# A transformer layer with causal attention and a gated feed-forward network

A Trainium2 kernel in raw Bass, and a series of changes to it. Each change is traced through the code, then its result is given.

The kernel runs 32 sequences of 256 tokens as 16 pairs, and every engine walks the same `SCHEDULE` of steps in software-pipelined slots that mix stages of neighbouring pairs. In an "s" step PE writes the scores of two heads into two banks of `ps`: columns 0:256 hold queries 128–255 against all keys, and columns 256:384 hold queries 0–127 against keys 0–127. VectorE adds the mask `causal`, takes row maxima into `m32`, and in "max" splits the negated maxima into two parts in `mhl`; PE transposes these and SP copies them into rows 28 and 29 of each 32-row group of `qs`, so that the "st" step recomputes the scores with the maximum subtracted. GPSIMD zeroes the keys after each query in `pt`, and a column of ones in `vst` yields the row sums. Each `Signal` is a semaphore with a fixed number of increments per pair, and waits name exact counts of it.

## The inputs

The reference program's inputs, by name, type and shape:

~~~text
L0_attn_x: float32 [32, 256, 128]
L0_attn_Wq: float32 [128, 128]
L0_attn_bq: float32 [128]
L0_attn_Wk: float32 [128, 128]
L0_attn_bk: float32 [128]
L0_attn_Wv: float32 [128, 128]
L0_attn_bv: float32 [128]
L0_attn_Wo: float32 [128, 128]
L0_attn_bo: float32 [128]
L0_ffn_w1_w: float32 [512, 128]
L0_ffn_w1_s: float32 [512]
L0_ffn_w2_w: float32 [512, 128]
L0_ffn_w2_s: float32 [512]
L0_ffn_h1_w: float32 [512, 512]
L0_ffn_h1_s: float32 [512]
L0_ffn_h2_w: float32 [512, 512]
L0_ffn_h2_s: float32 [512]
L0_ffn_w3_w: float32 [128, 512]
L0_ffn_w3_s: float32 [128]
~~~

## The kernel

This version passes the check below. Parts that the changes do not touch are left out, as marked.

~~~python
from contextlib import ExitStack
import numpy as np
import concourse.bass as bass
from concourse import mybir
F32 = mybir.dt.float32
F32R = mybir.dt.float32r
BF16 = mybir.dt.bfloat16
I32 = mybir.dt.int32
ALU = mybir.AluOpType
ACT = mybir.ActivationFunctionType
AX_X = mybir.AxisListType.X
P = 128
B, T, D = 32, 256, 128
H, HD = 16, 8
FF = 512
KT = FF // P
PAIRS = B // 2
TOK = 2 * T
TT = TOK // P
U, C = 4, 4
BIG = -(2.0 ** 100)
LOWEST = -3.0e38
EPS = 1e-5
ROW_DATA, ROW_MAX, ROWS = 4, 28, 30
Q_PARTS, K_PARTS = "hlh", "hhl"
AFTER_S = {
    0: [("gu", 0), ("pv", 1, 3)], 1: [("gu", 1), ("araw", 1), ("ghi", 0)], 2: [("gu", 2), ("atr", 1), ("anorm", 1), ("ghi", 1)],
    3: [("gu", 3), ("ghi", 2)], 4: [("atT", 1), ("ghi", 3), ("table", "gelu")],
    5: [("wo",), ("h", 1, 0)], 6: [("h", 1, 1), ("qx",)], 7: [("h", 1, 2), ("qq",)],
    8: [("h", 1, 3)], 9: [("mT", 0), ("qhi",), ("qstack",)], 10: [("h", 2, 0), ("zt", 1), ("lnstat", 1), ("rstd", 1)],
    11: [("h", 2, 1)], 12: [("lnnorm", 1), ("h", 2, 2)], 13: [("h", 2, 3)], 14: [("qk",), ("table", "exp")],
}
AFTER_ST = {
    0: [("w3",)], 1: [("mT", 1), ("res2",)], 2: [("khi",), ("kstack",), ("qv",)], 4: [("zt", 2), ("lnstat", 2)], 5: [("rstd", 2)],
    6: [("x1t",)], 7: [("lnnorm", 2)], 8: [("xload",), ("x1split",)], 11: [("araw", 0)], 13: [("atr", 0), ("anorm", 0)],
    15: [("atT", 0), ("table", "silu")],
}
HP = H // 2
def make_schedule():
    steps = []
    for n in range(2 * HP):
        steps.append(("s", n // HP, n % HP))
        if n % HP == HP - 1:
            steps.append(("max", n // HP))
        steps += AFTER_S.get(n, [])
    for n in range(2 * HP):
        steps.append(("st", n // HP, n % HP))
        steps.append(("sel", n // HP, n % HP))
        if n % 2 == 1:
            g = n // 2 - 2
            if g >= 0:
                steps.append(("pv", g // U, g % U))
            if g == 2 * U - 3:
                steps.append(("pv", 1, U - 2))
        steps += AFTER_ST.get(n, [])
    return steps
SCHEDULE = make_schedule()
STAGE_L = [("pv", 1, 3), ("araw", 1), ("atr", 1), ("anorm", 1), ("atT", 1),
           ("wo",), ("zt", 1), ("lnstat", 1), ("rstd", 1), ("lnnorm", 1), ("x1t",), ("x1split",)]
PAIR_OF_STAGE = {"Q": 1, "A": 0, "L": -1, "F": -2, "X": 2, "T": 0}
def stage_of(s):
    if s in STAGE_L:
        return "L"
    if s[0] in ("qx", "qq", "qhi", "qstack", "qk", "khi", "kstack", "qv"):
        return "Q"
    if s[0] in ("gu", "ghi", "h", "w3", "res2", "zt", "lnstat", "rstd", "lnnorm"):
        return "F"
    return {"xload": "X", "table": "T"}.get(s[0], "A")
F_UNITS = [(n, m) for m in range(KT) for n in ("g", "u")] + [
    ("h", i, m) for i in (1, 2) for m in range(KT)] + [("w3",), ("zt", 2)]
F_BY_ACT = [u for u in F_UNITS if u[0] in "gh"]
ONE_KINDS = ("qx", "qq", "qk", "qv", "mT", "atr", "atT", "wo", "zt", "x1t")
TABLES = [s for s in SCHEDULE if s[0] == "table"]
ONE_UNITS = [s for s in SCHEDULE if s[0] in ONE_KINDS and s != ("zt", 2)]
def build_layer(nc, x, wq, wk, wv, wo, vecs, bv, w1, w2, h1, h2, w3, qrows, krows, out):
    ctx = ExitStack()
    with ctx:
        def sb(name, shape, dt=F32):
            return ctx.enter_context(nc.sbuf_tensor(name, shape, dt))
        def sem(name):
            return ctx.enter_context(nc.semaphore(name))
        class Signal:
            def __init__(self, name, per, unit=1):
                self.sem, self.per, self.unit = sem(name), per, unit
            def wait(self, eng, pair, k=None):
                v = (pair * self.per + (self.per if k is None else k)) * self.unit
                if isinstance(v, int) and v <= 0:
                    return
                eng.wait_ge(self.sem, v)
        wq_sb, wk_sb = sb("wq_sb", [P, D]), sb("wk_sb", [P, D])
        wv_sb, wo_sb = sb("wv_sb", [P, D]), sb("wo_sb", [P, D])
        vec_sb = sb("vec_sb", [P, 4 + 4 * KT])
        bq_scaled = sb("bq_scaled", [P, 1])
        bv_sb = sb("bv_sb", [P, D])
        ident = sb("ident", [P, P])
        causal = sb("causal", [P, T], BF16)
        neg_half = sb("neg_half", [P, TT])
        ones_col = sb("ones_col", [P, 1])
        SPLIT = (("w1", FF), ("w2", FF), ("h1", KT * FF), ("h2", KT * FF), ("w3", KT * D))
        w_hi = {n: sb(n + "_hi", [P, c], F32R) for n, c in SPLIT}
        w_lo = {n: sb(n + "_lo", [P, c], F32R) for n, c in SPLIT}
        lo_max = sb("lo_max", [P, sum(c for _, c in SPLIT) // FF])
        lo_all = sb("lo_all", [P, 1])
        lo_flag = sb("lo_flag", [1, 1])
        table_in, table_out = sb("table_in", [1, 1]), sb("table_out", [1, 1])
        x_tok = sb("x_tok", [P, TT, D])
        xT = [sb(f"xT{i}", [P, TOK]) for i in range(2)]
        qk32 = [sb("q32", [P, TOK]), sb("k32", [P, TOK])]
        qk_hi = [sb("q_hi", [P, TOK], F32R), sb("k_hi", [P, TOK], F32R)]
        qk_lo = [sb("q_lo", [P, TOK], F32R), sb("k_lo", [P, TOK], F32R)]
        qs = [sb(f"qs{i}", [P, U, TOK], F32R) for i in range(2)]
        ks = [sb(f"ks{i}", [P, U, TOK], F32R) for i in range(2)]
        vst = [sb(f"vst{i}", [P, TT, U, C, 32]) for i in range(2)]
        m32 = sb("m32", [P, 2, C, U])
        mhl = sb("mhl", [P, 2, C, 2, U])
        mT_sb = sb("mT_sb", [32, T], F32R)
        pt = [sb(f"pt{i}", [P, C, 3 * P]) for i in range(U)]
        raw = sb("raw", [P, TOK])
        rT = sb("rT", [P, 4, P])
        rec = sb("rec", [P, 4, C, 2])
        attn = sb("attn", [P, 2, D])
        attT = sb("attT", [P, TOK])
        zT = [sb(f"zT{i}", [P, TOK]) for i in (1, 2)]
        st6 = [sb(f"st6_{i}", [P, TT, 6]) for i in (1, 2)]
        mv = [sb(f"mv{i}", [P, TT, 2]) for i in (1, 2)]
        ve = [sb(f"ve{i}", [P, TT]) for i in (1, 2)]
        rstd = [sb(f"rstd{i}", [P, TT]) for i in (1, 2)]
        x1 = sb("x1", [P, TT, D])
        x1T = [sb(f"x1T{i}", [P, TOK]) for i in range(2)]
# ... lines 130 to 135 left out
        ps = ctx.enter_context(nc.psum_tensor("ps", [P, 8, TOK], F32))
        SCORE, FB, PVB, ONE = ((0, 1), (2, 3)), (4, 5), 6, 7
        LN_BANK = (ONE, FB[1])
# ... lines 139 to 141 left out
        bq_ready = sem("bq_ready")
        pool_const, vst_zero = sem("pool_const"), sem("vst_zero")
        rows_done = sem("rows_done")
        split_hi, split_lo, split_mx = sem("split_hi"), sem("split_lo"), sem("split_mx")
        lo_summed, lo_product, flag_ready = sem("lo_summed"), sem("lo_product"), sem("flag_ready")
        x_loaded = Signal("x_loaded", 1, 16)
        q_full = Signal("q_full", 4)
        xT_ready = Signal("xT_ready", 1)
        qk32_ready = Signal("qk32_ready", 2)
        qkhi_ready = Signal("qkhi_ready", 2)
        qklo_ready = Signal("qklo_ready", 2)
        v_ready = Signal("v_ready", 2)
        stacked = Signal("stacked", 24, 16)
        s_full = Signal("s_full", 2 * HP)
        s_free = Signal("s_free", 2 * HP)
        m_step = Signal("m_step", 4)
        mT_full = Signal("mT_full", 2)
        mT_ready = Signal("mT_ready", 2)
        m_sent = Signal("m_sent", 8, 16)
        t_full = Signal("t_full", 2 * HP)
        t_free = Signal("t_free", 2 * HP)
        masked = Signal("masked", 2 * HP)
        pv_done = Signal("pv_done", 8)
        raw_ready = Signal("raw_ready", 2)
        at_full = Signal("at_full", 4)
        rT_ready = Signal("rT_ready", 2)
        rec_ready = Signal("rec_ready", 2)
        attn_ready = Signal("attn_ready", 8)
        attT_ready = Signal("attT_ready", 2)
        l_full = Signal("l_full", 3)
        e_full = Signal("e_full", 2)
# ... lines 173 to 194 left out
        def wait_one(eng, s, t, stages, before):
            uses = [(v, t - 1) for v in ONE_UNITS if stage_of(v) in before]
            uses += [(v, t) for v in ONE_UNITS[:ONE_UNITS.index(s)] if stage_of(v) in stages]
            if uses:
                v, of = uses[-1]
                signal, k = one_read[v]
                signal.wait(eng, of + PAIR_OF_STAGE[stage_of(v)], k)
        def wait_score_banks(eng, n, pair):
            if n < 2:
                t_free.wait(eng, pair - 1, n - 2 + 2 * HP + 1)
            elif n < 2 * HP + 2:
                s_free.wait(eng, pair, n - 1)
            else:
                t_free.wait(eng, pair, n - 2 * HP - 1)
# ... lines 209 to 221 left out
        def first_slot(slot):
            slot(-1, 1, "QX", "")
        def later_slots(eng, slot):
            full = "ALQFX"
            slot(0, 0, "AQX", "QX")
            slot(1, 1, "ALQX", "AQX")
            slot(2, 0, full, "ALQX")
            slot(3, 1, full, full)
            with eng.Fori(0, (PAIRS - 6) // 2) as i:
                slot(2 * i + 4, 0, full, full)
                slot(2 * i + 5, 1, full, full)
            slot(PAIRS - 2, 0, "ALQF", full)
            slot(PAIRS - 1, 1, "ALF", "ALQF")
            slot(PAIRS, 0, "LF", "ALF")
            slot(PAIRS + 1, 1, "F", "LF")
        def steps(t, par, stages):
            for s in SCHEDULE:
                stage = stage_of(s)
                if stage in stages or stage == "T":
                    d = PAIR_OF_STAGE[stage]
                    yield s, t + d, (par + d) % 2
# ... lines 243 to 247 left out
        steps_passed = {n: sem("passed_" + n) for n in ("sp", "dve", "pool")}
        def carry(eng, name):
            eng.sem_inc(steps_passed[name], 1)
        block = ctx.enter_context(nc.Block())
        @block.sync
        def _(sp):
            def load_x(q):
                sp.dma_start(x_tok[:], x[q]).then_inc(x_loaded.sem, 16)
            load_x(0)
            for dst, src in ((wq_sb, wq), (vec_sb, vecs), (wk_sb, wk), (wv_sb, wv)):
                sp.dma_start(dst[:], src).then_inc(proj_in, 16)
            sp.dma_start(bv_sb[:], bv.broadcast_to([P, D])).then_inc(proj_in, 16)
            for i, src in enumerate((qrows, krows)):
                sp.dma_start(sg[:, i, :], src).then_inc(rows_in, 16)
            sp.dma_start(wo_sb[:], wo).then_inc(ffn_in, 16)
            src = {"w1": w1, "w2": w2, "h1": h1, "h2": h2, "w3": w3}
            for name, cols, buf in staged:
                sp.dma_start(buf, src[name][:, cols]).then_inc(ffn_in, 16)
            sp.wait_ge(rows_done, ROWS_DONE)
            def slot(t, par, stages, before):
                for s, q, p in steps(t, par, stages):
                    kind = s[0]
                    if kind == "xload":
                        q_full.wait(sp, q - 1, 1)
                        carry(sp, "sp")
                        load_x(q)
                    elif kind in ("qstack", "kstack"):
                        w = ("qstack", "kstack").index(kind)
                        stack = (qs, ks)[w][p]
                        t_full.wait(sp, q - 2)
                        carry(sp, "sp")
                        qklo_ready.wait(sp, q, w + 1)
                        carry(sp, "sp")
                        for part, letter in enumerate((Q_PARTS, K_PARTS)[w]):
                            src = (qk_hi if letter == "h" else qk_lo)[w]
                            for c in range(C):
                                r = 32 * c + ROW_DATA + HD * part
                                sp.dma_start(stack[r:r + HD, :, :].bitcast(F32),
                                             src[32 * c:32 * c + 32, :].bitcast(F32)
                                             ).then_inc(stacked.sem, 16)
                    elif kind == "mT":
                        b = s[1]
                        mT_ready.wait(sp, q, b + 1)
                        carry(sp, "sp")
                        for c in range(C):
                            r = 32 * c + ROW_MAX
                            sp.dma_start(qs[p][r:r + 2, :, b * T:(b + 1) * T].bitcast(F32),
                                         mT_sb[8 * c:8 * c + 8, :].bitcast(F32)).then_inc(m_sent.sem, 16)
                    elif kind == "lnnorm" and s[1] == 2:
                        ln_part[1].wait(sp, q)
                        carry(sp, "sp")
                        sp.dma_start(out[q], o_tok[:]).then_inc(stored.sem, 16)
            first_slot(slot)
            later_slots(sp, slot)
            stored.wait(sp, PAIRS - 1)
        @block.tensor
        def _(pe):
            def slot_program(split_weights):
                def ff_group(acc, name, col, hi, lo, wait_hi, wait_lo):
                    n = len(col)
                    for k in range(n):
                        wait_hi(k)
                        pe.matmul(acc, w_hi[name][:, col[k]:col[k] + P], hi(k), start=(k == 0), stop=False)
                        if split_weights:
                            pe.matmul(acc, w_lo[name][:, col[k]:col[k] + P], hi(k),
                                      start=False, stop=False)
                    for k in range(n):
                        wait_lo(k)
                        last = pe.matmul(acc, w_hi[name][:, col[k]:col[k] + P], lo(k),
                                         start=False, stop=(k == n - 1))
                    return last
                def slot(t, par, stages, before):
                    for s, q, p in steps(t, par, stages):
# ... lines 321 to 323 left out
                        if kind == "qx":
                            x_loaded.wait(pe, q)
                            for j in range(TT):
                                last = pe.transpose(ps[:, ONE, j * P:(j + 1) * P], x_tok[:, j, :], ident[:])
                            last.then_inc(q_full.sem, 1)
                        elif kind in ("qq", "qk"):
                            w = ("qq", "qk").index(kind)
                            xT_ready.wait(pe, q)
                            pe.matmul(ps[:, ONE, :], (wq_sb, wk_sb)[w][:], xT[p][:],
                                      start=True, stop=True).then_inc(q_full.sem, 1)
                        elif kind == "qv":
                            for j in range(TT):
                                last = pe.matmul(ps[:, ONE, j * P:(j + 1) * P], xT[p][:, j * P:(j + 1) * P],
                                                 wv_sb[:], start=True, stop=True)
                            last.then_inc(q_full.sem, 1)
                        elif kind == "s":
                            _, b, n = s
                            u, banks = n // 2, SCORE[n % 2]
                            if (b, n) == (0, 0):
                                stacked.wait(pe, q)
                            wait_score_banks(pe, HP * b + n, q)
                            heads = []
                            for e, bank in enumerate(banks):
                                c = 2 * (n % 2) + e
                                rows = slice(32 * c, 32 * c + ROW_MAX)
                                heads.append((bank, qs[p][rows, u, b * T:(b + 1) * T],
                                              ks[p][rows, u, b * T:(b + 1) * T]))
                            for bank, qr, kr in heads:
                                pe.matmul(ps[:, bank, 0:T], qr[:, P:T], kr, start=True, stop=False,
                                          skip_group_check=True)
                            for bank, qr, kr in heads:
                                last = pe.matmul(ps[:, bank, T:T + P], qr[:, 0:P], kr[:, 0:P], start=False,
                                                 stop=True, skip_group_check=True)
                            last.then_inc(s_full.sem, 1)
                        elif kind == "mT":
                            b = s[1]
                            m_step.wait(pe, q, 2 * b + 2)
                            for it in range(2):
                                last = pe.transpose(ps[0:32, ONE, it * P:(it + 1) * P],
                                                    mhl[:, it].rearrange("p c a u -> p (c a u)"), ident[:])
                            last.then_inc(mT_full.sem, 1)
                        elif kind == "st":
                            _, b, n = s
                            u, banks = n // 2, SCORE[n % 2]
                            if n == 0:
                                m_sent.wait(pe, q, 4 * b + 4)
                            wait_score_banks(pe, 2 * HP + HP * b + n, q)
                            for e, bank in enumerate(banks):
                                c = 2 * (n % 2) + e
                                qr = qs[p][32 * c:32 * c + ROWS, u, b * T:(b + 1) * T]
                                kr = ks[p][32 * c:32 * c + ROWS, u, b * T:(b + 1) * T]
                                pe.matmul(ps[:, bank, 0:P], kr[:, P:T], qr[:, P:T], start=True, stop=False,
                                          skip_group_check=True)
                                last = pe.matmul(ps[:, bank, P:P + T], kr[:, 0:P], qr, start=False,
                                                 stop=True, skip_group_check=True)
                            last.then_inc(t_full.sem, 1)
                        elif kind == "pv":
# ... lines 381 to 388 left out
                            for kb in (0, 1):
                                for c in range(C):
                                    acc = ps[32 * c:32 * c + 32, PVB, o + P * kb:o + T]
                                    pr = pt[u][:, c, P:P + T] if kb == 0 else pt[u][:, c, 0:P]
                                    last = pe.matmul(acc, vst[p][:, 2 * b + kb, u, c, :], pr,
                                                     start=(kb == 0 and not odd), stop=(kb == 1 and odd == 1),
                                                     skip_group_check=True)
                            last.then_inc(pv_done.sem, 1)
                        elif kind == "atr":
                            raw_ready.wait(pe, q, s[1] + 1)
                            for j in range(4):
                                last = pe.transpose(ps[:, ONE, j * P:(j + 1) * P], raw[:, j * P:(j + 1) * P],
                                                    ident[:])
                            last.then_inc(at_full.sem, 1)
                        elif kind == "atT":
                            attn_ready.wait(pe, q, 4 * s[1] + 4)
                            for j in range(2):
                                last = pe.transpose(ps[:, ONE, j * P:(j + 1) * P], attn[:, j, :], ident[:])
                            last.then_inc(at_full.sem, 1)
                        elif kind == "wo":
                            attT_ready.wait(pe, q)
                            pe.matmul(ps[:, ONE, :], wo_sb[:], attT[:], start=True, stop=True
                                      ).then_inc(l_full.sem, 1)
                        elif kind == "zt":
# ... lines 413 to 437 left out
                            def wait_hi(k):
                                if m == 0 and layer == 1:
                                    h0hi_ready.wait(pe, q, k + 1)
                                elif m == 0:
                                    hhi_ready.wait(pe, q, k + 1)
                            def wait_lo(k):
                                if m == 0:
                                    hlo_ready.wait(pe, q, KT * (layer - 1) + k + 1)
# ... lines 446 to 456 left out
                return slot
            pe.wait_ge(pool_const, POOL_CONSTS)
            pe.wait_ge(proj_in, 16 * PROJ_LOADS)
            first_slot(slot_program(split_weights=False))
            pe.wait_ge(lo_summed, 1)
            v_ready.wait(pe, 0)
            pe.matmul(ps[0:1, ONE, 0:1], lo_all[:], ones_col[:], start=True, stop=True).then_inc(lo_product, 1)
            pe.wait_ge(flag_ready, 1)
            flag = pe.value_load(lo_flag[0:1, 0:1].bitcast(I32))
# ... lines 466 to 470 left out
        def _(act):
            act.wait_ge(proj_in, 16 * PROJ_LOADS)
            nc.scalar.mul(bq_scaled[:], vec_sb[:, 0:1], float(HD) ** -0.5).then_inc(bq_ready, 1)
            act.wait_ge(bq_ready, 1)
            act.wait_ge(pool_const, POOL_CONSTS)
            def slot(t, par, stages, before):
                for s, q, p in steps(t, par, stages):
# ... lines 478 to 552 left out
            act.wait_ge(ffn_in, 16 * (1 + len(staged)))
            for name, cols, buf in staged:
                nc.scalar.copy(w_hi[name][:, cols], buf).then_inc(split_hi, 1)
            later_slots(act, slot)
        @block.vector
        def _(dve):
            dve.wait_ge(rows_in, 32)
            for i in range(2):
                for w, stack in enumerate((qs[i], ks[i])):
                    for u in range(U):
                        nc.vector.tensor_copy(stack[:, u, :], sg[:, w, :]).then_inc(rows_done, 1)
            dve.wait_ge(vst_zero, 2)
            for i in range(2):
                for odd in range(2):
                    for j in range(TT):
                        nc.vector.memset(vst[i][:, j, odd::2, :, 16 * odd + HD:16 * odd + HD + 1],
                                         1.0).then_inc(rows_done, 1)
            dve.wait_ge(rows_done, ROWS_DONE)
            dve.wait_ge(proj_in, 16 * PROJ_LOADS)
            dve.wait_ge(pool_const, POOL_CONSTS)
            def slot(t, par, stages, before):
                for s, q, p in steps(t, par, stages):
                    kind = s[0]
                    if kind in ("qhi", "khi"):
                        w = ("qhi", "khi").index(kind)
                        qk32_ready.wait(dve, q, w + 1)
                        stacked.wait(dve, q - 1)
                        nc.vector.tensor_copy(qk_hi[w][:], qk32[w][:]).then_inc(qkhi_ready.sem, 1)
                        qkhi_ready.wait(dve, q, w + 1)
                        nc.vector.tensor_tensor(qk_lo[w][:], qk32[w][:], qk_hi[w][:].bitcast(F32),
                                                ALU.subtract).then_inc(qklo_ready.sem, 1)
                    elif kind == "qv":
                        q_full.wait(dve, q, 4)
                        pv_done.wait(dve, q - 2)
                        pv = ps[:, ONE, :].rearrange("p (j v e c d) -> p j v e c d", j=TT, v=2, e=2, c=C)
                        bb = bv_sb[:].rearrange("p (j v e c d) -> p j v e c d", j=1, v=2, e=2, c=C)
                        vv = vst[p][:].rearrange("p j (v e) c d -> p j v e c d", e=2)
                        for odd in range(2):
                            nc.vector.tensor_tensor(
                                vv[:, :, :, odd, :, 16 * odd:16 * odd + HD],
                                pv[:, :, :, odd],
                                bb[:, :, :, odd].broadcast_to([P, TT, 2, C, HD]),
                                ALU.add).then_inc(v_ready.sem, 1)
                    elif kind == "s":
                        _, b, n = s
                        u, c = n // 2, 2 * (n % 2)
                        first, last = SCORE[n % 2]
                        s_full.wait(dve, q, HP * b + n + 1)
                        if n == 0:
                            m_step.wait(dve, q, 2 * b)
                        carry(dve, "dve")
                        for e, bank in enumerate((first, last)):
                            for it, cols, mask in ((1, slice(0, T), causal[:]), (0, slice(T, T + P), causal[:, P:T])):
                                part = nc.vector.tensor_tensor_reduce(
                                    ps[:, bank, cols], ps[:, bank, cols], mask, 1.0, LOWEST,
                                    ALU.add, ALU.max, m32[:, it, c + e, u:u + 1])
                        part.then_inc(s_free.sem, 1)
                    elif kind == "max":
                        b = s[1]
                        s_free.wait(dve, q, HP * (b + 1))
                        mT_full.wait(dve, q, b)
                        nc.vector.tensor_scalar(mhl[:, :, :, 0].bitcast(F32R), m32[:], -1.0, None,
                                                ALU.mult).then_inc(m_step.sem, 1)
                        m_step.wait(dve, q, 2 * b + 1)
                        for it in range(2):
                            last = nc.vector.scalar_tensor_tensor(
                                out=mhl[:, it, :, 1], in0=m32[:, it], scalar=-1.0,
                                in1=mhl[:, it, :, 0], op0=ALU.mult, op1=ALU.subtract)
                        last.then_inc(m_step.sem, 1)
                    elif kind == "mT":
                        b = s[1]
                        mT_full.wait(dve, q, b + 1)
                        m_sent.wait(dve, q, 4 * b)
                        nc.vector.tensor_copy(mT_sb[:], ps[0:32, ONE, 0:T]).then_inc(mT_ready.sem, 1)
                    elif s == ("araw", 0):
                        pv_done.wait(dve, q, 4)
                        at_full.wait(dve, q - 1, 3)
                        nc.vector.tensor_copy(raw[:], ps[:, PVB, :]).then_inc(raw_ready.sem, 1)
                    elif kind == "anorm":
                        b = s[1]
                        rT_ready.wait(dve, q, b + 1)
                        rv = rT[:].rearrange("p a (c e k) -> p a c e k", c=C, e=2)
                        nc.vector.reciprocal(rec[:], rv[:, :, :, :, HD]).then_inc(rec_ready.sem, 1)
                        rec_ready.wait(dve, q, b + 1)
                        at_full.wait(dve, q, 2 * b)
                        for half in range(2):
                            for it in range(2):
                                a = 2 * half + it
                                o = attn[:, it, 64 * half:64 * half + 64].rearrange(
                                    "p (e c d) -> p c e d", e=2, c=C)
                                nc.vector.tensor_tensor(
                                    o, rv[:, a, :, :, 0:HD],
                                    rec[:, a].unsqueeze(3).broadcast_to([P, C, 2, HD]),
                                    ALU.mult).then_inc(attn_ready.sem, 1)
                    elif kind == "wo":
                        l_full.wait(dve, q, 1)
                        l_full.wait(dve, q - 1, 2)
                        nc.vector.scalar_tensor_tensor(
                            out=zT[0][:], in0=ps[:, ONE, :], scalar=vec_sb[:, 2:3],
                            in1=xT[p][:], op0=ALU.add, op1=ALU.add).then_inc(zT_ready[0].sem, 1)
                    elif kind == "lnstat":
                        n = s[1] - 1
                        (l_full, e_full)[n].wait(dve, q, 2)
                        ln_part[n].wait(dve, q - 1)
                        for j in range(TT):
                            nc.vector.bn_stats(st6[n][:, j, :], ps[:, LN_BANK[n], j * P:(j + 1) * P]
                                               ).then_inc(ln_stats[n].sem, 1)
                        for j in range(TT):
                            if j == 0:
                                ln_stats[n].wait(dve, q)
                                carry(dve, "dve")
                            nc.vector.bn_aggr(mv[n][:, j, :], st6[n][:, j, :]).then_inc(ln_mv[n].sem, 1)
                    elif kind == "lnnorm":
                        n = s[1] - 1
# ... lines 667 to 672 left out
                        for j in range(TT):
                            nc.vector.tensor_scalar(
                                dst[:, j, :], ps[:, LN_BANK[n], j * P:(j + 1) * P], mv[n][:, j, 0:1],
                                rstd[n][:, j:j + 1], ALU.subtract, ALU.mult).then_inc(ln_part[n].sem, 1)
                    elif kind == "x1split":
                        x1T_ready.wait(dve, q)
                        f_full.wait(dve, q - 1, 2 * KT)
                        nc.vector.tensor_copy(x1hi[:], x1T[p][:]).then_inc(x1hi_ready.sem, 1)
                        x1hi_ready.wait(dve, q)
                        nc.vector.tensor_tensor(x1lo[:], x1T[p][:], x1hi[:].bitcast(F32),
                                                ALU.subtract).then_inc(x1lo_ready.sem, 1)
                    elif kind == "gu":
# ... lines 685 to 688 left out
                        hlo_ready.wait(dve, q, m - 3)
                        nc.vector.scalar_tensor_tensor(
                            out=hf[:, m % 4, :], in0=ps[:, FB[unit[0] == "u"], :],
                            scalar=vec_sb[:, 4 + KT + m:5 + KT + m], in1=sg[:, m % 2, :],
                            op0=ALU.mult, op1=ALU.mult).then_inc(f_dve.sem, 1)
                    elif kind == "res2":
                        e_full.wait(dve, q, 1)
                        e_full.wait(dve, q - 1, 2)
                        nc.vector.scalar_tensor_tensor(
                            out=zT[1][:], in0=ps[:, FB[0], :], scalar=vec_sb[:, 3:4],
                            in1=x1T[p][:], op0=ALU.mult, op1=ALU.add).then_inc(zT_ready[1].sem, 1)
            first_slot(slot)
            dve.wait_ge(ffn_in, 16 * (1 + len(staged)))
            for n, (name, cols, buf) in enumerate(staged):
                dve.wait_ge(split_hi, n + 1)
                nc.vector.tensor_tensor(w_lo[name][:, cols], buf, w_hi[name][:, cols].bitcast(F32),
                                        ALU.subtract).then_inc(split_lo, 1)
                dve.wait_ge(split_lo, n + 1)
                nc.vector.tensor_reduce(lo_max[:, n:n + 1], w_lo[name][:, cols].bitcast(F32), AX_X, ALU.max,
                                        apply_absolute_value=True).then_inc(split_mx, 1)
            dve.wait_ge(split_mx, len(staged))
            nc.vector.tensor_reduce(lo_all[:], lo_max[:], AX_X, ALU.max).then_inc(lo_summed, 1)
            dve.wait_ge(lo_product, 1)
            nc.vector.tensor_copy(lo_flag[:], ps[0:1, ONE, 0:1]).then_inc(flag_ready, 1)
            later_slots(dve, slot)
        @block.gpsimd
        def _(pool):
            nc.gpsimd.memset(ident[:], 0.0).then_inc(pool_const, 1)
            nc.gpsimd.memset(causal[:], 0.0).then_inc(pool_const, 1)
            nc.gpsimd.memset(neg_half[:], -0.5).then_inc(pool_const, 1)
            nc.gpsimd.memset(ones_col[:], 1.0).then_inc(pool_const, 1)
            nc.gpsimd.memset(table_in[:], 0.0).then_inc(pool_const, 1)
            pool.wait_ge(pool_const, 5)
            nc.gpsimd.affine_select(out=ident[:], in_=ident[:], compare_op=ALU.not_equal, fill=1.0, base=0,
                                    pattern=[[-1, P]], channel_multiplier=1).then_inc(pool_const, 1)
            nc.gpsimd.affine_select(out=causal[:], in_=causal[:], compare_op=ALU.is_ge, fill=BIG, base=P,
                                    pattern=[[-1, T]], channel_multiplier=1).then_inc(pool_const, 1)
            for i in range(2):
                nc.gpsimd.memset(vst[i][:], 0.0).then_inc(vst_zero, 1)
            def slot(t, par, stages, before):
                for s, q, p in steps(t, par, stages):
                    kind = s[0]
                    if kind == "sel":
                        _, b, n = s
                        u, c = n // 2, 2 * (n % 2)
                        t_free.wait(pool, q, HP * b + n + 1)
                        carry(pool, "pool")
                        diag = pt[u][:, c:c + 2, 0:2 * P]
                        nc.gpsimd.affine_select(out=diag, in_=diag, compare_op=ALU.is_ge, fill=0.0, base=0,
                                                pattern=[[0, 2], [0, 2], [1, P]],
                                                channel_multiplier=-1).then_inc(masked.sem, 1)
                    elif kind == "rstd":
                        n = s[1] - 1
                        ln_mv[n].wait(pool, q)
                        carry(pool, "pool")
                        nc.gpsimd.tensor_scalar(ve[n][:], mv[n][:, :, 1], EPS, None, ALU.add
                                                ).then_inc(ln_ve[n].sem, 1)
                        ln_ve[n].wait(pool, q)
                        nc.gpsimd.tensor_tensor(rstd[n][:], ve[n][:], neg_half[:], ALU.pow
                                                ).then_inc(ln_rstd[n].sem, 1)
                    elif kind in ("gu", "h"):
                        layer, m = (0, s[1]) if kind == "gu" else (s[1], s[2])
                        n = layer * KT + m
                        if layer:
                            hhi_ready.wait(pool, q, n - KT + 1)
                        else:
                            h0hi_ready.wait(pool, q, m + 1)
                        nc.gpsimd.tensor_tensor(h_lo[layer % 2][:, m, :], hf[:, n % 4, :],
                                                h_hi[layer % 2][:, m, :].bitcast(F32),
                                                ALU.subtract).then_inc(hlo_ready.sem, 1)
            first_slot(slot)
            later_slots(pool, slot)
PROJ_LOADS = 5
POOL_CONSTS = 7
ROWS_DONE = 4 * U + 4 * TT
def stack_rows():
    pos = np.tile(np.arange(T), 2).astype(np.float32)
    q = np.zeros((C, 32, TOK), np.float32)
    k = np.zeros((C, 32, TOK), np.float32)
    q[:, 0], k[:, 0] = 1.0, pos
    q[:, 1], k[:, 1] = -pos, 1.0
    for row, edge in ((2, 64), (3, 192)):
        q[:, row], k[:, row] = np.where(pos < edge, BIG, 0.0), (pos >= edge)
    k[:, ROW_MAX:ROW_MAX + 2] = 1.0
    return q.reshape(P, TOK), k.reshape(P, TOK)
def kernel(**inputs):
    import concourse.bacc as _bacc
    from concourse import mybir as _mybir
    from concourse.bass_utils import run_bass_kernel_spmd as _run
    a = {k: np.asarray(v) for k, v in inputs.items()}
    order = np.arange(D).reshape(U, C, HD).transpose(1, 2, 0).reshape(-1)
    def tiles(w):
        o, i = w.shape
        return w.T.reshape(i // P, P, o).transpose(1, 0, 2).reshape(P, -1)
# ... lines 783 to 795 left out
    }
    nc = _bacc.Bacc("TRN2", target_bir_lowering=False, num_devices=1)
    feed, args = {}, []
    for name, v in arrays.items():
        feed[f"in_{name}"] = np.ascontiguousarray(v)
        args.append(nc.dram_tensor(f"in_{name}", v.shape, _mybir.dt.from_np(v.dtype), kind="ExternalInput").ap())
    out = nc.dram_tensor("out_0", (PAIRS, P, TT, D), F32, kind="ExternalOutput").ap()
# ... lines 803 to 807 left out
~~~

## The check

Each version is built for the chip and then run in the instruction-level simulator with its race detector on. The run must end, and the outputs must be finite and agree with the reference within bounds. A version can fail by a data race (a PSUM bank conflict among them), a semaphore race, a deadlock, NaN or inf, wrong values, a read of memory that it has not written, or a refusal by the build. The simulator fills memory that was never written with NaN and refuses most reads of bytes that still belong to an earlier tile.

## Change 1, to the kernel above

~~~diff
--- before.py
+++ after.py
@@ -111,6 +111,7 @@
         qs = [sb(f"qs{i}", [P, U, TOK], F32R) for i in range(2)]
         ks = [sb(f"ks{i}", [P, U, TOK], F32R) for i in range(2)]
         vst = [sb(f"vst{i}", [P, TT, U, C, 32]) for i in range(2)]
+        masked_s = sb("masked_s", [P, 2, T], BF16)
         m32 = sb("m32", [P, 2, C, U])
         mhl = sb("mhl", [P, 2, C, 2, U])
         mT_sb = sb("mT_sb", [32, T], F32R)
@@ -600,11 +601,10 @@
                         s_full.wait(dve, q, HP * b + n + 1)
                         if n == 0:
                             m_step.wait(dve, q, 2 * b)
-                        carry(dve, "dve")
                         for e, bank in enumerate((first, last)):
                             for it, cols, mask in ((1, slice(0, T), causal[:]), (0, slice(T, T + P), causal[:, P:T])):
                                 part = nc.vector.tensor_tensor_reduce(
-                                    ps[:, bank, cols], ps[:, bank, cols], mask, 1.0, LOWEST,
+                                    masked_s[:, it, 0:cols.stop - cols.start], ps[:, bank, cols], mask, 1.0, LOWEST,
                                     ALU.add, ALU.max, m32[:, it, c + e, u:u + 1])
                         part.then_inc(s_free.sem, 1)
                     elif kind == "max":
~~~

The change sends the elementwise output of `tensor_tensor_reduce` to a new BF16 buffer `masked_s` instead of `ps`, and removes `carry(dve, "dve")` from the "s" step. Two things are to be checked: whether the reads of `ps` and writes of `m32` stay ordered by the `s_full` and `m_step` waits alone, and whether repeated writes of `masked_s` are ordered as the check requires.

VectorE waits for `s_full` at 16q + 8b + n + 1, the count of this step, before the four `tensor_tensor_reduce` instructions read `ps`. At `n == 0` it also waits for `m_step` at 4q + 2b, which counts both increments of every earlier "max", the reader of `m32`. Inside a step the four `m32` columns differ in `it` or `c + e`. The removed `carry` only incremented a semaphore after those waits, so both orders stand.

The buffer `masked_s` is [P, 2, T], and its index uses `it` and the width of `cols`, but neither `e` nor `bank`. With `e` = 0 the step writes `masked_s[:, 1, 0:256]` and `masked_s[:, 0, 0:128]`; with `e` = 1 it writes exactly these bytes again. Only the fourth instruction increments anything, and no wait stands inside the loop. The third instruction thus overwrites the first one's output with no semaphore between them: a data race. The fourth against the second, and the next step against this one, are further cases that come later in the program. Since `masked_s` is given no reader, a chip would lose nothing; only the check's rule is broken.

Verdict: it fails with a data race.

Result: the version failed with a data race.

~~~text
RaceCondition: Single-core race (core 0)
WRITE(masked_s) without proper synchronization with prior op WRITE(masked_s) which is DVE instruction #63, but this WRITE is only synchronized with DVE instructions through #62.
Prior Instruction I-10158 : DVE TENSOR_TENSOR_REDUCE_ADD_MAX wait:S[s_full]>=1 out=[dt.bfloat16@masked_s_set+256:[[512, 128], [1, 256]], dt.float32@m32_set+16:[[32, 128], [1, 1]]] in=[dt.float32@ps_set:[[4096, 128], [1, 256]], dt.bfloat16@causal_set:[[256, 128], [1, 256]], -300000000000000000000000000000000000000, 1] isa_opcode=174 verify=True op_name=TENSOR_TENSOR_REDUCE_ADD_MAX rd1_en=True subdim=0 shape=CustomDveShape.TTSS imm2=0.0 row=1 perf_max=0 stateful=False 
[cut]
~~~

## Change 2, to the kernel above

~~~diff
--- before.py
+++ after.py
@@ -19,7 +19,6 @@
 TT = TOK // P
 U, C = 4, 4
 BIG = -(2.0 ** 100)
-LOWEST = -3.0e38
 EPS = 1e-5
 ROW_DATA, ROW_MAX, ROWS = 4, 28, 30
 Q_PARTS, K_PARTS = "hlh", "hhl"
@@ -93,7 +92,8 @@
         bq_scaled = sb("bq_scaled", [P, 1])
         bv_sb = sb("bv_sb", [P, D])
         ident = sb("ident", [P, P])
-        causal = sb("causal", [P, T], BF16)
+        ident_bf = sb("ident_bf", [P, P], BF16)
+        mask2 = sb("mask2", [P, 2, P], BF16)
         neg_half = sb("neg_half", [P, TT])
         ones_col = sb("ones_col", [P, 1])
         SPLIT = (("w1", FF), ("w2", FF), ("h1", KT * FF), ("h2", KT * FF), ("w3", KT * D))
@@ -111,6 +111,7 @@
         qs = [sb(f"qs{i}", [P, U, TOK], F32R) for i in range(2)]
         ks = [sb(f"ks{i}", [P, U, TOK], F32R) for i in range(2)]
         vst = [sb(f"vst{i}", [P, TT, U, C, 32]) for i in range(2)]
+        mx3 = sb("mx3", [P, C, U, 3])
         m32 = sb("m32", [P, 2, C, U])
         mhl = sb("mhl", [P, 2, C, 2, U])
         mT_sb = sb("mT_sb", [32, T], F32R)
@@ -154,7 +155,7 @@
         stacked = Signal("stacked", 24, 16)
         s_full = Signal("s_full", 2 * HP)
         s_free = Signal("s_free", 2 * HP)
-        m_step = Signal("m_step", 4)
+        m_step = Signal("m_step", 8)
         mT_full = Signal("mT_full", 2)
         mT_ready = Signal("mT_ready", 2)
         m_sent = Signal("m_sent", 8, 16)
@@ -352,12 +353,16 @@
                                 pe.matmul(ps[:, bank, 0:T], qr[:, P:T], kr, start=True, stop=False,
                                           skip_group_check=True)
                             for bank, qr, kr in heads:
-                                last = pe.matmul(ps[:, bank, T:T + P], qr[:, 0:P], kr[:, 0:P], start=False,
-                                                 stop=True, skip_group_check=True)
+                                pe.matmul(ps[:, bank, T:T + P], qr[:, 0:P], kr[:, 0:P], start=False,
+                                          stop=False, skip_group_check=True)
+                            for bank, qr, kr in heads:
+                                last = pe.matmul(ps[:, bank, P:T + P], ident_bf[:],
+                                                 mask2[:].rearrange("p a k -> p (a k)"),
+                                                 start=False, stop=True, skip_group_check=True)
                             last.then_inc(s_full.sem, 1)
                         elif kind == "mT":
                             b = s[1]
-                            m_step.wait(pe, q, 2 * b + 2)
+                            m_step.wait(pe, q, 4 * b + 4)
                             for it in range(2):
                                 last = pe.transpose(ps[0:32, ONE, it * P:(it + 1) * P],
                                                     mhl[:, it].rearrange("p c a u -> p (c a u)"), ident[:])
@@ -599,21 +604,22 @@
                         first, last = SCORE[n % 2]
                         s_full.wait(dve, q, HP * b + n + 1)
                         if n == 0:
-                            m_step.wait(dve, q, 2 * b)
-                        carry(dve, "dve")
-                        for e, bank in enumerate((first, last)):
-                            for it, cols, mask in ((1, slice(0, T), causal[:]), (0, slice(T, T + P), causal[:, P:T])):
-                                part = nc.vector.tensor_tensor_reduce(
-                                    ps[:, bank, cols], ps[:, bank, cols], mask, 1.0, LOWEST,
-                                    ALU.add, ALU.max, m32[:, it, c + e, u:u + 1])
-                        part.then_inc(s_free.sem, 1)
+                            m_step.wait(dve, q, 4 * b)
+                        nc.vector.tensor_reduce(
+                            mx3[:, c:c + 2, u, :],
+                            ps[:, first:last + 1, 0:3 * P].rearrange("p e (a k) -> p e a k", a=3),
+                            AX_X, ALU.max).then_inc(s_free.sem, 1)
                     elif kind == "max":
                         b = s[1]
                         s_free.wait(dve, q, HP * (b + 1))
+                        nc.vector.tensor_tensor(m32[:, 1], mx3[:, :, :, 0], mx3[:, :, :, 1],
+                                                ALU.max).then_inc(m_step.sem, 1)
+                        nc.vector.tensor_copy(m32[:, 0], mx3[:, :, :, 2]).then_inc(m_step.sem, 1)
+                        m_step.wait(dve, q, 4 * b + 2)
                         mT_full.wait(dve, q, b)
                         nc.vector.tensor_scalar(mhl[:, :, :, 0].bitcast(F32R), m32[:], -1.0, None,
                                                 ALU.mult).then_inc(m_step.sem, 1)
-                        m_step.wait(dve, q, 2 * b + 1)
+                        m_step.wait(dve, q, 4 * b + 3)
                         for it in range(2):
                             last = nc.vector.scalar_tensor_tensor(
                                 out=mhl[:, it, :, 1], in0=m32[:, it], scalar=-1.0,
@@ -714,15 +720,17 @@
         @block.gpsimd
         def _(pool):
             nc.gpsimd.memset(ident[:], 0.0).then_inc(pool_const, 1)
-            nc.gpsimd.memset(causal[:], 0.0).then_inc(pool_const, 1)
+            nc.gpsimd.memset(ident_bf[:], 0.0).then_inc(pool_const, 1)
+            nc.gpsimd.memset(mask2[:], 0.0).then_inc(pool_const, 1)
             nc.gpsimd.memset(neg_half[:], -0.5).then_inc(pool_const, 1)
             nc.gpsimd.memset(ones_col[:], 1.0).then_inc(pool_const, 1)
             nc.gpsimd.memset(table_in[:], 0.0).then_inc(pool_const, 1)
-            pool.wait_ge(pool_const, 5)
-            nc.gpsimd.affine_select(out=ident[:], in_=ident[:], compare_op=ALU.not_equal, fill=1.0, base=0,
-                                    pattern=[[-1, P]], channel_multiplier=1).then_inc(pool_const, 1)
-            nc.gpsimd.affine_select(out=causal[:], in_=causal[:], compare_op=ALU.is_ge, fill=BIG, base=P,
-                                    pattern=[[-1, T]], channel_multiplier=1).then_inc(pool_const, 1)
+            pool.wait_ge(pool_const, 6)
+            for m in (ident, ident_bf):
+                nc.gpsimd.affine_select(out=m[:], in_=m[:], compare_op=ALU.not_equal, fill=1.0, base=0,
+                                        pattern=[[-1, P]], channel_multiplier=1).then_inc(pool_const, 1)
+            nc.gpsimd.affine_select(out=mask2[:], in_=mask2[:], compare_op=ALU.is_ge, fill=BIG, base=0,
+                                    pattern=[[0, 2], [-1, P]], channel_multiplier=1).then_inc(pool_const, 1)
             for i in range(2):
                 nc.gpsimd.memset(vst[i][:], 0.0).then_inc(vst_zero, 1)
             def slot(t, par, stages, before):
@@ -759,7 +767,7 @@
             first_slot(slot)
             later_slots(pool, slot)
 PROJ_LOADS = 5
-POOL_CONSTS = 7
+POOL_CONSTS = 9
 ROWS_DONE = 4 * U + 4 * TT
 def stack_rows():
     pos = np.tile(np.arange(T), 2).astype(np.float32)
~~~

The change applies the causal mask by a matmul of `ident_bf` and `mask2`, reduces each pair of banks into `mx3`, forms `m32` in "max", and renumbers `m_step` to eight per pair. Two things are to be checked: whether the mask matmul accumulates onto both diagonal blocks in `ps[:, bank, P:T + P]`, and whether each `m_step` wait matches the increments made before it.

Per bank, the `start=True` matmul clears the bank's written bits and fills columns 0:256. The next one, with `start=False`, finds 256:384 clear and overwrites there. The mask matmul addresses columns 128:384, where every bit is now set, so by the Trainium skill (PSUM — Partial Sum Buffer) it accumulates. With `ident_bf` stationary it adds `mask2` itself: 0 where partition minus k is at least 0, else -2^100, exact in BF16, in both halves. PE waits for `POOL_CONSTS` = 9, which is six memsets and three selects. Both diagonal blocks are masked.

In "max", `tensor_tensor` and `tensor_copy` bring `m_step` to 8q + 4b + 2, and the wait at `4 * b + 2` holds `tensor_scalar` until `m32` is complete. `tensor_scalar` makes it 4b + 3, and that wait holds the `scalar_tensor_tensor` pair until `mhl[:, :, :, 0]` is written. The second of the pair makes 4b + 4, which PE's transposes await. At `n == 0`, `4 * b` keeps `mx3` from being overwritten before the preceding "max" ends. Two halves give eight, the period of the signal.

Verdict: it passes the check.

Result: the version passed the check.

## Change 3, on top of change 2

~~~diff
--- before.py
+++ after.py
@@ -343,19 +343,14 @@
                             if (b, n) == (0, 0):
                                 stacked.wait(pe, q)
                             wait_score_banks(pe, HP * b + n, q)
-                            heads = []
                             for e, bank in enumerate(banks):
                                 c = 2 * (n % 2) + e
-                                rows = slice(32 * c, 32 * c + ROW_MAX)
-                                heads.append((bank, qs[p][rows, u, b * T:(b + 1) * T],
-                                              ks[p][rows, u, b * T:(b + 1) * T]))
-                            for bank, qr, kr in heads:
+                                qr = qs[p][32 * c:32 * c + ROW_MAX, u, b * T:(b + 1) * T]
+                                kr = ks[p][32 * c:32 * c + ROW_MAX, u, b * T:(b + 1) * T]
                                 pe.matmul(ps[:, bank, 0:T], qr[:, P:T], kr, start=True, stop=False,
                                           skip_group_check=True)
-                            for bank, qr, kr in heads:
                                 pe.matmul(ps[:, bank, T:T + P], qr[:, 0:P], kr[:, 0:P], start=False,
                                           stop=False, skip_group_check=True)
-                            for bank, qr, kr in heads:
                                 last = pe.matmul(ps[:, bank, P:T + P], ident_bf[:],
                                                  mask2[:].rearrange("p a k -> p (a k)"),
                                                  start=False, stop=True, skip_group_check=True)
~~~

The change issues the three matmuls of the "s" step head by head, finishing one bank before the next, instead of issuing each kind for both heads in turn. Two things are to be checked: whether each bank's `start=True` matmul still precedes its accumulating matmuls without touching the other bank, and whether the `s_full` increment on `last` still covers both banks.

Head `e` uses row group `c = 2 * (n % 2) + e` and its own bank of `SCORE[n % 2]`, so the two heads never share a bank. Inside one pass of the loop the bank receives the `start=True` matmul over columns 0:256, then the `start=False` one over 256:384, then the mask over 128:384. The first clears the written bits of the one 2 KiB bank that it writes; the second overwrites clear columns; the mask adds to set ones. The second head's `start=True` comes after the first bank is finished and clears only the other bank. `wait_score_banks` stays ahead of the loop, so both banks are free before either is written.

`last` is rebound in each pass and ends as the mask matmul of `e` = 1, the sixth of the step. The Trainium skill (TensorE: Matmul & The Clock Gate) states that matmuls complete in program order, so the single increment on it follows all six. VectorE waits for `HP * b + n + 1` and then reduces `ps[:, first:last + 1, 0:3 * P]`, with both banks complete.

Verdict: it passes the check.

Result: the version passed the check.
